# A change to a kernel

A Trainium2 kernel in Tile for eight cores. Each change is traced through the code before it is run; then its result is given, and at the end why.

## The reference

~~~python
import numpy as np
import jax
import jax.numpy as jnp
def _softmax(x, axis=-1):
    return jax.nn.softmax(x, axis=axis)
def _gelu(x):
    return jax.nn.gelu(x, approximate=True)
def _silu(x):
    return jax.nn.silu(x)
def _sigmoid(x):
    return jax.nn.sigmoid(x)
def _layernorm(x, axis=-1, eps=1e-05):
    m = jnp.mean(x, axis=axis, keepdims=True)
    v = jnp.var(x, axis=axis, keepdims=True)
    return (x - m) / jnp.sqrt(v + eps)
def _scatter_add(tgt, idx, src, axis=0):
    return tgt.at[idx].add(src)
def _segment_sum(src, seg, n):
    return jax.ops.segment_sum(src, seg, n)
kernel_name = 'mk_xattn_ffn_d1_seqx_r2_7ed6f2'
def setup_float32(seed: int=0):
    np.random.seed(seed)
    _w = jnp.asarray
    def _rec_inputs():
        import jax
        import jax.numpy as jnp
        _rk = jax.random.key(0)
        x = -0.0002928 + 1 * jax.random.normal(jax.random.fold_in(_rk, 1), (16, 224, 512), jnp.float32)
        _lenS = 224 - jax.random.randint(jax.random.fold_in(_rk, 7), (16,), 0, max(1, 224 // 4) + 1, jnp.int32)
        _lenS2 = 750 - jax.random.randint(jax.random.fold_in(_rk, 8), (16,), 0, max(1, 750 // 4) + 1, jnp.int32)
        _ctx_1024P = jax.random.normal(jax.random.fold_in(_rk, 11), (16, 16, 512), jnp.float32)
        _ctx_1024c = jax.random.dirichlet(jax.random.fold_in(_rk, 511), 0.3 * jnp.ones((16,), jnp.float32), (16, 750))
        _ctx_1024t = jnp.einsum('bsk,bkd->bsd', _ctx_1024c, _ctx_1024P)
        _ctx_1024t = _ctx_1024t * jax.lax.rsqrt(jnp.mean(jnp.square(_ctx_1024t)) + 1e-12) * 0.953939
        ctx_1024 = -1.39393e-06 + 0.999914 * (_ctx_1024t + 0.3 * jax.random.normal(jax.random.fold_in(_rk, 611), (16, 750, 512), jnp.float32))
        return (x, ctx_1024)
    x, ctx_1024 = _rec_inputs()
    def _L0_xattn_setup():
        import jax, jax.numpy as jnp
        import numpy as np
        EMBED_DIM = 512
        NUM_HEADS = 16
        HEAD_DIM = EMBED_DIM // NUM_HEADS
        key = jax.random.key(0)
        ks = jax.random.split(key, 7)
        B, S, E = (2, 1024, EMBED_DIM)
        bound = float(np.sqrt(6.0 / (E + E)))
        mkw = lambda k: jax.random.uniform(k, (E, E), jnp.float32, -bound, bound)
        return {'query': jax.random.normal(ks[0], (B, S, E), jnp.float32), 'key': jax.random.normal(ks[1], (B, S, E), jnp.float32), 'value': jax.random.normal(ks[2], (B, S, E), jnp.float32), 'Wq': mkw(ks[3]), 'Wk': mkw(ks[4]), 'Wv': mkw(ks[5]), 'Wo': mkw(ks[6])}
    _L0_xattn_all = _L0_xattn_setup()
    _L0_xattn_in = {k: v for k, v in _L0_xattn_all.items() if k in ('Wq', 'Wk', 'Wv', 'Wo')}
    del _L0_xattn_all
    def _L0_ffn_setup():
        import jax, jax.numpy as jnp
        import numpy as np
        HIDDEN = 512
        FF = 2048
        N_EXPERTS = 8
        CAP_FACTOR = 1.0
        B, S = (4, 1024)
        STD = 0.02
        def _gelu(x):
            return x * 0.5 * (1.0 + jax.lax.erf(x / 1.41421))
        key = jax.random.key(0)
        ks = jax.random.split(key, 6)
        x = jax.random.normal(ks[0], (B, S, HIDDEN), dtype=jnp.float32)
        W_sw = jax.random.normal(ks[1], (HIDDEN, N_EXPERTS), dtype=jnp.float32) * STD
        b_sw = jnp.zeros((N_EXPERTS,), dtype=jnp.float32)
        W1 = jax.random.normal(ks[2], (N_EXPERTS, HIDDEN, FF), dtype=jnp.float32) * STD
        b1 = jnp.zeros((N_EXPERTS, FF), dtype=jnp.float32)
        W2 = jax.random.normal(ks[3], (N_EXPERTS, FF, HIDDEN), dtype=jnp.float32) * STD
        b2 = jnp.zeros((N_EXPERTS, HIDDEN), dtype=jnp.float32)
        return {'x': x, 'W_sw': W_sw, 'b_sw': b_sw, 'W1': W1, 'b1': b1, 'W2': W2, 'b2': b2}
    _L0_ffn_all = _L0_ffn_setup()
    _L0_ffn_in = {k: v for k, v in _L0_ffn_all.items() if k in ('W_sw', 'b_sw', 'W1', 'b1', 'W2', 'b2')}
    del _L0_ffn_all
    return {'x': x, 'ctx_1024': ctx_1024, 'L0_xattn_Wq': _L0_xattn_in['Wq'], 'L0_xattn_Wk': _L0_xattn_in['Wk'], 'L0_xattn_Wv': _L0_xattn_in['Wv'], 'L0_xattn_Wo': _L0_xattn_in['Wo'], 'L0_ffn_W_sw': _L0_ffn_in['W_sw'], 'L0_ffn_b_sw': _L0_ffn_in['b_sw'], 'L0_ffn_W1': _L0_ffn_in['W1'], 'L0_ffn_b1': _L0_ffn_in['b1'], 'L0_ffn_W2': _L0_ffn_in['W2'], 'L0_ffn_b2': _L0_ffn_in['b2']}
def reference_float32(x, ctx_1024, L0_xattn_Wq, L0_xattn_Wk, L0_xattn_Wv, L0_xattn_Wo, L0_ffn_W_sw, L0_ffn_b_sw, L0_ffn_W1, L0_ffn_b1, L0_ffn_W2, L0_ffn_b2):
    import jax
    import jax.numpy as jnp
    def _L0_xattn_ref(query, key, value, Wq, Wk, Wv, Wo):
        import jax, jax.numpy as jnp
        import numpy as np
        EMBED_DIM = 512
        NUM_HEADS = 16
        HEAD_DIM = EMBED_DIM // NUM_HEADS
        B, L, E = query.shape
        H, D = (NUM_HEADS, HEAD_DIM)
        scale = D ** (-0.5)
        q = (query @ Wq.T).reshape(B, L, H, D) * scale
        k = (key @ Wk.T).reshape(B, -1, H, D)
        v = (value @ Wv.T).reshape(B, -1, H, D)
        scores = jax.nn.sigmoid(jnp.einsum('blhd,bshd->bhls', q, k))
        o = jnp.einsum('bhls,bshd->blhd', scores, v).reshape(B, L, E)
        return o @ Wo.T
    def _L0_ffn_ref(x, W_sw, b_sw, W1, b1, W2, b2):
        import jax, jax.numpy as jnp
        import numpy as np
        HIDDEN = 512
        FF = 2048
        N_EXPERTS = 8
        CAP_FACTOR = 1.0
        B, S = (4, 1024)
        STD = 0.02
        def _gelu(x):
            return x * 0.5 * (1.0 + jax.lax.erf(x / 1.41421))
        Bb, Ss, D = x.shape
        T = Bb * Ss
        E = W1.shape[0]
        capacity = int(CAP_FACTOR * T / E)
        xf = x.reshape(T, D)
        logits = xf @ W_sw + b_sw
        probs = jax.nn.softmax(logits, axis=-1)
        pmax = jnp.max(probs, axis=-1)
        routes = jnp.argmax(probs, axis=-1)
        factor = pmax / jax.lax.stop_gradient(pmax)
        xs = xf * factor[:, None]
        onehot = jax.nn.one_hot(routes, E, dtype=jnp.int32)
        pos = jnp.cumsum(onehot, axis=0) - 1
        pos_tok = jnp.take_along_axis(pos, routes[:, None], axis=1)[:, 0]
        keep = pos_tok < capacity
        pos_safe = jnp.where(keep, pos_tok, capacity)
        buf = jnp.zeros((E, capacity + 1, D), dtype=xs.dtype)
        buf = buf.at[routes, pos_safe].set(xs)
        buf = buf[:, :capacity]
        h = _gelu(jnp.einsum('ecd,edf->ecf', buf, W1) + b1[:, None, :])
        expert_out = jnp.einsum('ecf,efd->ecd', h, W2) + b2[:, None, :]
        gathered = expert_out[routes, jnp.minimum(pos_tok, capacity - 1)]
        final = jnp.where(keep[:, None], gathered, xs)
        return final.reshape(Bb, Ss, D)
    x = x + _L0_xattn_ref(_layernorm(x, axis=-1), ctx_1024, ctx_1024, L0_xattn_Wq, L0_xattn_Wk, L0_xattn_Wv, L0_xattn_Wo)
    x = x + _L0_ffn_ref(_layernorm(x, axis=-1), L0_ffn_W_sw, L0_ffn_b_sw, L0_ffn_W1, L0_ffn_b1, L0_ffn_W2, L0_ffn_b2)
    return x
_drawn_inputs = setup_float32
def setup_float32(seed=0):
    import zlib
    import numpy as np
    out = dict(_drawn_inputs(seed))
    spreads = {'L0_ffn_b_sw': (0.0, 0.8), 'L0_ffn_b1': (0.0, 2.0), 'L0_ffn_b2': (0.0, 2.0)}
    factors = {'L0_ffn_W_sw': 8.0, 'L0_ffn_W1': 8.0, 'L0_ffn_W2': 8.0}
    for name, (base, spread) in spreads.items():
        noise = np.random.default_rng([zlib.crc32(name.encode()), seed]).standard_normal(out[name].shape)
        drawn = base * np.exp(spread * noise) if base else spread * noise
        out[name] = jnp.asarray(drawn.astype(out[name].dtype))
    for name, factor in factors.items():
        out[name] = (out[name] * factor).astype(out[name].dtype)
    return out
def setup_inputs():
    return {k: jnp.asarray(v).astype(jnp.bfloat16) for k, v in setup_float32(0).items()}
def reference(**inputs):
    out = reference_float32(**{k: v.astype(jnp.float32) for k, v in inputs.items()})
    return jax.tree.map(lambda v: v.astype(jnp.bfloat16), out)
~~~

## The kernel

This version passes the check below.

~~~python
import concourse.bass as bass
from concourse import mybir
from concourse.replica_groups import get_cc_xor_peer_info
BF = mybir.dt.bfloat16
F32 = mybir.dt.float32
I32 = mybir.dt.int32
U32 = mybir.dt.uint32
ACT = mybir.ActivationFunctionType
ALU = mybir.AluOpType
ENG = mybir.EngineType
R8 = ("core_a", "core_b", "hbm")
D = 512
NB = 2
L = 224
ST = 6
SK = 125
TT = 4
TP = 112
NT = 32
FF = 2048
E = 8
DW = D // 2
ROW = DW + 2
BIG = 8192.0
UN = (128, 128, 128, 64)
TILES = [(u, h) for u in range(4) for h in range(UN[u] // 64)]
NQ = len(TILES)
GROUPS = [list(range(8))]
def input_shard_spec():
    return {
        "x": (R8, None, None),
        "ctx_1024": (R8, None, None),
        "L0_ffn_W1": (R8, None, None),
        "L0_ffn_b1": (R8, None),
        "L0_ffn_W2": (R8, None, None),
        "L0_ffn_b2": (R8, None),
    }
def kernel(tc, ins, outs):
    nc = tc.nc
    out = outs[0].rearrange("b l d -> (b l) d")
    x = ins["x"].rearrange("b l d -> (b l) d")
    ctx = ins["ctx_1024"].rearrange("b s d -> (b s) d")
    wd = {n: ins["L0_xattn_W" + n] for n in "kqvo"}
    wsw = ins["L0_ffn_W_sw"]
    bsw = ins["L0_ffn_b_sw"]
    w1 = ins["L0_ffn_W1"].rearrange("e d f -> (e d) f")
    b1 = ins["L0_ffn_b1"].rearrange("e f -> (e f)")
    w2 = ins["L0_ffn_W2"].rearrange("e f d -> (e f) d")
    b2 = ins["L0_ffn_b2"]
    xr = nc.dram_tensor("xr", [E, TT, TP, ROW], I32)
    with (
        tc.sbuf_pool(name="const", bufs=1) as cp,
        tc.sbuf_pool(name="work", bufs=3) as wp,
        tc.psum_pool(name="ps_big", bufs=3) as pb,
        tc.psum_pool(name="ps_small", bufs=2) as psm,
    ):
        rcnt = cp.tile([2 * E, E], BF, name="rcnt")
        ridx = cp.tile([128, E, 4], F32, name="ridx")
        idx_all = cp.tile([128, E, 4], I32, name="idx_all")
        y0_all = cp.tile([TP, E, 2, D], BF, name="y0_all")
        rows_all = [cp.tile([128, E // 2, D], BF, name="rows_all%d" % q) for q in range(NQ)]
        with (
            tc.collective(
                replica_groups=GROUPS,
                shared_outs=[xr[:, :, :, :], rcnt[:], ridx[:], idx_all[:], y0_all[:]] + [r[:] for r in rows_all],
                sems=7 + NQ,
            ) as cc,
            tc.manual_schedule(engines={ENG.PE, ENG.Activation, ENG.DVE, ENG.Pool}),
        ):
            _body(tc, nc, cc, cp, wp, pb, psm, out, x, ctx, wd, wsw, bsw, w1, b1, w2, b2, xr, rcnt, ridx, idx_all, y0_all, rows_all)
def _body(tc, nc, cc, cp, wp, pb, psm, out, x, ctx, wd, wsw, bsw, w1, b1, w2, b2, xr, rcnt, ridx, idx_all, y0_all, rows_all):
    V, S, P, G = nc.vector, nc.scalar, nc.tensor, nc.gpsimd
    pid = nc.vector.partition_id()
    pid_sp = nc.sync.partition_id()
    def to_rank0(dst, src, sem, acquire):
        for arm in tc.SwitchCoreId([ENG.Pool]):
            rank = arm.logical % 8
            masks = {r: get_cc_xor_peer_info(arm.logical - rank + r, r, node_id_4=arm.node_id_4) for r in range(8)}
            to = masks[rank]
            cc.remote_dma(dst(rank), src, remote_sem=sem, pid=to.peer_pid, routing_id=to.peer_routing_id, dma_engine_mask=to.peer_dma_mask)
            if rank == 0:
                cc.wait_inc(sem, sum(m.peer_dma_mask.bit_count() for m in masks.values()), acquire=acquire)
    early_cm = tc.sbuf_pool(name="early", bufs=1)
    ep = early_cm.__enter__()
    w_sb = {n: ep.tile([128, 4, D], BF, name="w_sb_" + n) for n in "kqv"}
    wv_ = {n: wd[n].rearrange("(m p) i -> p m i", p=128) for n in "kqvo"}
    ctx_sb = [ep.tile([SK, ST, D], BF, name="ctx_sb%d" % b, tag="ctx_sb") for b in range(1)]
    ctx_v = ctx.rearrange("(b p t) d -> p b t d", b=NB, t=ST)
    x_sb = cp.tile([TP, TT, D], BF, name="x_sb")
    x_v = x.rearrange("(j p) d -> p j d", p=TP)
    nc.sync.dma_start(out=w_sb["k"][:, 0], in_=wv_["k"][:, 0])
    nc.scalar.dma_start(out=x_sb[:, 0:2], in_=x_v[:, 0:2])
    nc.sync.dma_start(out=ctx_sb[0][:], in_=ctx_v[:, 0])
    nc.scalar.dma_start(out=w_sb["q"][:, 0], in_=wv_["q"][:, 0])
    nc.sync.dma_start(out=w_sb["v"][:], in_=wv_["v"])
    nc.sync.dma_start(out=w_sb["k"][:, 1:], in_=wv_["k"][:, 1:])
    nc.sync.dma_start(out=w_sb["q"][:, 1:], in_=wv_["q"][:, 1:])
    nc.sync.dma_start(out=x_sb[:, 2:4], in_=x_v[:, 2:4])
    wsw_sb = cp.tile([128, 4, E], BF, name="wsw_sb")
    nc.sync.dma_start(out=wsw_sb[:], in_=wsw.rearrange("(k p) e -> p k e", p=128))
    bsw_sb = cp.tile([TP, E], BF, name="bsw_sb")
    nc.sync.dma_start(out=bsw_sb[:], in_=bsw[:].partition_broadcast(TP))
    b1_sb = cp.tile([16, 128], BF, name="b1_sb")
    nc.sync.dma_start(out=b1_sb[:], in_=b1.rearrange("(t p) -> t p", p=128))
    b2_sb = cp.tile([128, D], BF, name="b2_sb")
    nc.sync.dma_start(out=b2_sb[:], in_=b2[0, :].partition_broadcast(128))
    w1_sb = cp.tile([128, 4, FF], BF, name="w1_sb")
    nc.sync.dma_start(out=w1_sb[:], in_=w1.rearrange("(k p) f -> p k f", p=128))
    w2_sb = cp.tile([128, 16, D], BF, name="w2_sb")
    nc.sync.dma_start(out=w2_sb[:], in_=w2.rearrange("(k p) d -> p k d", p=128))
    ident = cp.tile([128, 128], BF, name="ident")
    ones = cp.tile([128, 128], BF, name="ones")
    G.memset(ones[:], 1.0)
    G.affine_select(out=ident[:], in_=ones[:], pattern=[[1, 128]], compare_op=ALU.is_equal, fill=0.0, base=0, channel_multiplier=-1)
    mhalf = cp.tile([128, 1], F32, name="mhalf")
    G.memset(mhalf[:], -0.5)
    tri = cp.tile([128, 128], BF, name="tri")
    G.affine_select(out=tri[:], in_=ones[:], pattern=[[1, 128]], compare_op=ALU.is_ge, fill=0.0, base=0, channel_multiplier=-1)
    warm = cp.tile([1, 1], F32, name="warm")
    S.activation(out=warm[:], in_=mhalf[:1], func=ACT.Sigmoid)
    def late_consts():
        c = {}
        c["iota_e"] = cp.tile([TP, E], U32, name="iota_e")
        G.iota(c["iota_e"][:], pattern=[[1, E]], base=0, channel_multiplier=0)
        c["iota_s"] = cp.tile([TP, 448], BF, name="iota_s")
        G.iota(c["iota_s"][:], pattern=[[1, 448]], base=-224, channel_multiplier=0, allow_small_or_imprecise_dtypes=True)
        c["zero"] = cp.tile([128, 4 * 2 * E], BF, name="zero")
        G.memset(c["zero"][:], 0.0)
        c["row_p"] = cp.tile([TP, 1], F32, name="row_p")
        G.iota(c["row_p"][:], pattern=[[0, 1]], base=0, channel_multiplier=1, allow_small_or_imprecise_dtypes=True)
        tab = cp.tile([TP, NT], F32, name="tab")
        G.iota(tab[:], pattern=[[TP, NT]], base=TP, channel_multiplier=0, allow_small_or_imprecise_dtypes=True)
        c["row_t"] = cp.tile([TP, TT], F32, name="row_t")
        V.tensor_copy(out=c["row_t"][:], in_=tab[:, bass.ds(pid * TT, TT)])
        low = cp.tile([2 * E, E], BF, name="low")
        G.memset(low[:], 1.0)
        G.affine_select(out=low[:], in_=low[:], pattern=[[2, E]], compare_op=ALU.is_ge, fill=0.0, base=-1, channel_multiplier=-1)
        c["lower"] = cp.tile([2 * E, TP], BF, name="lower")
        V.tensor_copy(out=c["lower"][:], in_=low[:, bass.ds(pid, 1)].to_broadcast([2 * E, TP]))
        c["pick"] = cp.tile([TP, 2, 2], BF, name="pick")
        G.memset(c["pick"][:], 0.0)
        for h in range(2):
            G.memset(c["pick"][:, h, h:h + 1], 1.0)
        for g in xg:
            G.memset(g[:], 0)
        for q in range(NQ):
            G.memset(rows_all[q][:].rearrange("p r d -> p (r d)").bitcast(F32), 0.0)
        return c
    xg = [cp.tile([128, ROW], I32, name="xg%d" % u) for u in range(4)]
    wT = {n: cp.tile([128, 4, D], BF, name="wT_" + n) for n in "kqvo"}
    ctxT = ep.tile([128, 4, NB, ST, SK], BF, name="ctxT")
    xnT = cp.tile([128, 4, TT, TP], BF, name="xnT")
    kT = ep.tile([128, 4, NB, ST, SK], BF, name="kT")
    v_sb = ep.tile([SK, NB, ST, D], BF, name="v_sb")
    qT = cp.tile([128, 4, NB, L], BF, name="qT")
    oT = cp.tile([128, 4, NB, L], BF, name="oT")
    def copy_v(o, i):
        V.tensor_copy(out=o, in_=i)
    def copy_s(o, i):
        S.copy(out=o, in_=i)
    def copy_g(o, i):
        G.tensor_copy(out=o, in_=i)
    def small(shape, dt, name):
        return psm.tile(shape, dt, name=name, tag="small")
    def big(shape, dt, name):
        return pb.tile(shape, dt, name=name, tag="big")
    def transpose_w(n, m, alloc=small, cp_=copy_v):
        ps = alloc([128, 4, 128], BF, "ps_t")
        for i in range(4):
            P.transpose(ps[:, i], w_sb[n][:, m, i * 128:(i + 1) * 128], ident[:])
        cp_(wT[n][:, :, m * 128:(m + 1) * 128], ps[:])
    def transpose_ctx(b, i, alloc=small, cp_=copy_v):
        ps = alloc([128, 6, 128], BF, "ps_t")
        for t in range(ST):
            P.transpose(ps[:, t, :SK], ctx_sb[b][:, t, i * 128:(i + 1) * 128], ident[:SK, :SK])
        cp_(ctxT[:, i, b], ps[:, :, :SK])
    def ln_stats(src, n, nm):
        st = wp.tile([128, 6], F32, name="st_" + nm, tag="st", bufs=4)
        V.bn_stats(out=st[:n], in_=src)
        mv = wp.tile([128, 2], F32, name="mv_" + nm, tag="mv", bufs=4)
        V.bn_aggr(out=mv[:n], in_=st[:n])
        ve = wp.tile([128, 1], F32, name="ve_" + nm, tag="ve", bufs=4)
        V.tensor_scalar(out=ve[:n], in0=mv[:n, 1:2], scalar1=1e-5, scalar2=None, op0=ALU.add)
        rs = wp.tile([128, 1], F32, name="rs_" + nm, tag="rs", bufs=4)
        G.tensor_tensor(out=rs[:n], in0=ve[:n], in1=mhalf[:n], op=ALU.pow)
        return mv, ve, rs
    def transpose_rows(dst, src, n, alloc=small, cp_=copy_v):
        ps = alloc([128, 4, 128], BF, "ps_r")
        for i in range(4):
            P.transpose(ps[:, i, :n], src[:, i * 128:(i + 1) * 128], ident[:n, :n])
        cp_(dst, ps[:, :, :n])
    xln = {}
    def x_stats(j):
        xln[j] = ln_stats(x_sb[:, j], TP, "x")
    def x_norm(j):
        mv, _, rs = xln.pop(j)
        xn = wp.tile([TP, D], BF, name="xn", tag="row", bufs=3)
        V.tensor_scalar(out=xn[:], in0=x_sb[:, j], scalar1=mv[:TP, 0:1], scalar2=rs[:TP], op0=ALU.subtract, op1=ALU.mult)
        xln[j] = xn
    def x_t(j, alloc=small, cp_=copy_v):
        transpose_rows(xnT[:, :, j, :], xln.pop(j), TP, alloc, cp_)
    def proj_k(b, m, hf, alloc=small, cp_=copy_v):
        ps = alloc([128, 3 * SK], F32, "ps_k")
        for i in range(4):
            P.matmul(ps[:], lhsT=wT["k"][:, i, m * 128:(m + 1) * 128], rhs=ctxT[:, i, b, hf * 3:hf * 3 + 3, :], start=(i == 0), stop=(i == 3))
        cp_(kT[:, m, b, hf * 3:hf * 3 + 3, :], ps[:])
    def proj_v(b, t, alloc=small):
        ps = alloc([SK, D], F32, "ps_v")
        for i in range(4):
            P.matmul(ps[:], lhsT=ctxT[:, i, b, t, :], rhs=wT["v"][:, i, :], start=(i == 0), stop=(i == 3))
        copy_v(v_sb[:, b, t, :], ps[:])
    def proj_q(m, b, alloc=small, cp_=copy_v):
        ps = alloc([128, L], F32, "ps_q")
        for i in range(4):
            P.matmul(ps[:], lhsT=wT["q"][:, i, m * 128:(m + 1) * 128], rhs=xnT[:, i, 2 * b:2 * b + 2, :], start=(i == 0), stop=(i == 3))
        cp_(qT[:, m, b], ps[:])
    pts = {}
    def scores(g):
        b, m, tp = g // 12, (g % 12) // 3, g % 3
        scs = [big([SK, 2, 512], F32, "sc") for _ in range(2)]
        for t2 in range(2):
            for hh in range(4):
                P.matmul(
                    scs[hh // 2][:, hh % 2, t2 * L:(t2 + 1) * L],
                    lhsT=kT[hh * 32:(hh + 1) * 32, m, b, tp * 2 + t2, :],
                    rhs=qT[hh * 32:(hh + 1) * 32, m, b, :],
                    start=True, stop=True,
                )
        pts[g] = []
        for hp in range(2):
            pt = wp.tile([SK, 2, 2, L], BF, name="pt", bufs=12)
            S.activation(out=pt[:].rearrange("p a b l -> p a (b l)"), in_=scs[hp][:, :, :2 * L], func=ACT.Sigmoid, scale=32.0 ** -0.5)
            pts[g].append(pt)
    o_ps = {}
    def av(g, alloc=small):
        b, m, tp = g // 12, (g % 12) // 3, g % 3
        if tp == 0:
            o_ps[0] = alloc([128, L], F32, "o_ps")
        for t2 in range(2):
            t = tp * 2 + t2
            for hh in range(4):
                P.matmul(
                    o_ps[0][hh * 32:(hh + 1) * 32, :],
                    lhsT=v_sb[:, b, t, m * 128 + hh * 32:m * 128 + (hh + 1) * 32],
                    rhs=pts[g][hh // 2][:, hh % 2, t2, :],
                    start=(t == 0), stop=(t == ST - 1),
                )
        del pts[g]
        if tp == 2:
            copy_v(oT[:, m, b, :], o_ps[0][:])
    x1f = cp.tile([TP, 2, D], F32, name="x1f")
    xrow = cp.tile([TP, TT, ROW], I32, name="xrow")
    onehot = cp.tile([TP, TT, E], BF, name="onehot")
    y0 = cp.tile([TP, 2, D], BF, name="y0")
    csum = cp.tile([TP, E], F32, name="csum")
    K = {}
    def router_consts():
        ps = small([TP, E], F32, "ps_c")
        for i in range(4):
            P.matmul(ps[:], lhsT=ones[:, :TP], rhs=wsw_sb[:, i, :], start=(i == 0), stop=(i == 3))
        copy_v(csum[:], ps[:])
    class Half:
        def __init__(self, b):
            self.b = b
            self.x1b = [wp.tile([TP, D], BF, name="x1b", tag="row", bufs=3) for _ in range(2)]
            self.x1T = [wp.tile([128, 4, TP], BF, name="x1T", bufs=2) for _ in range(2)]
            self.mv = cp.tile([TP, 2, 2], F32, name="mv%d" % b)
            self.st = cp.tile([TP, 2, 6], F32, name="st%d" % b)
            self.x1 = [None, None]
        def wo(self, lh, ps, m0, m1):
            if m0 == 0:
                P.matmul(ps, lhsT=ident[:TP, :TP], rhs=x_sb[:, 2 * self.b + lh], start=True, stop=False)
            for m in range(m0, m1):
                P.matmul(ps, lhsT=oT[:, m, self.b, lh * TP:(lh + 1) * TP], rhs=wT["o"][:, m, :], start=False, stop=(m == 3))
        def stats(self, lh, src):
            V.bn_stats(out=self.st[:, lh], in_=src)
        def scales_a(self):
            b, mv = self.b, self.mv
            for lh in range(2):
                V.bn_aggr(out=mv[:, lh], in_=self.st[:, lh])
            self.ve = cp.tile([TP, 2], F32, name="ve%d" % b)
            V.tensor_scalar(out=self.ve[:], in0=mv[:, :, 1], scalar1=1e-5, scalar2=None, op0=ALU.add)
            self.rs = cp.tile([TP, 2], F32, name="rs%d" % b)
            G.tensor_tensor(out=self.rs[:], in0=self.ve[:], in1=mhalf[:TP, 0:1].to_broadcast([TP, 2]), op=ALU.pow)
        def scales_b(self):
            b, mv = self.b, self.mv
            meta = xrow[:, 2 * b:2 * b + 2, DW:].bitcast(F32)
            V.tensor_copy(out=meta[:, :, 1], in_=mv[:, :, 0])
            t0 = cp.tile([TP, 2, E], F32, name="t0%d" % b)
            V.tensor_tensor(out=t0[:], in0=csum[:].unsqueeze(1).to_broadcast([TP, 2, E]), in1=mv[:, :, 0:1].to_broadcast([TP, 2, E]), op=ALU.mult)
            V.tensor_tensor(out=meta[:, :, 0], in0=self.ve[:], in1=self.rs[:], op=ALU.mult)
            t1 = cp.tile([TP, 2, E], F32, name="t1%d" % b)
            V.tensor_tensor(out=t1[:], in0=bsw_sb[:].unsqueeze(1).to_broadcast([TP, 2, E]), in1=meta[:, :, 0:1].to_broadcast([TP, 2, E]), op=ALU.mult)
            self.off = cp.tile([TP, 2, E], F32, name="off%d" % b)
            V.tensor_tensor(out=self.off[:], in0=t0[:], in1=t1[:], op=ALU.subtract)
            self.nmr = cp.tile([TP, 2], F32, name="nmr%d" % b)
            V.scalar_tensor_tensor(out=self.nmr[:], in0=mv[:, :, 0], scalar=-1.0, in1=self.rs[:], op0=ALU.mult, op1=ALU.mult)
            self.rs1 = cp.tile([TP, 2], F32, name="rs1%d" % b)
            V.tensor_scalar(out=self.rs1[:], in0=self.rs[:], scalar1=1.0, scalar2=None, op0=ALU.add)
        def norm(self, lh, src, on_act, plus_x):
            dst = y0[:, lh] if plus_x else xrow[:, 2 * self.b + lh, :DW].bitcast(BF)
            scale = (self.rs1 if plus_x else self.rs)[:, lh:lh + 1]
            if on_act:
                S.activation(out=dst, in_=src, func=ACT.Identity, bias=self.nmr[:, lh:lh + 1], scale=scale)
            else:
                G.tensor_scalar(out=dst, in0=src, scalar1=scale, scalar2=self.nmr[:, lh:lh + 1], op0=ALU.mult, op1=ALU.add)
        def transposes(self, lh, alloc, cp_):
            transpose_rows(self.x1T[lh][:], self.x1b[lh], TP, alloc, cp_)
        def logits(self, alloc=small):
            lps = alloc([TP, 2, E], F32, "lps")
            for lh in range(2):
                for i in range(4):
                    P.matmul(lps[:, lh], lhsT=self.x1T[lh][:, i, :], rhs=wsw_sb[:, i, :], start=(i == 0), stop=(i == 3))
            lg = cp.tile([TP, 2, E], F32, name="lg%d" % self.b)
            V.tensor_tensor(out=lg[:], in0=lps[:], in1=self.off[:], op=ALU.subtract)
            mx = cp.tile([TP, 2, 8], F32, name="mx%d" % self.b)
            ix = cp.tile([TP, 2, 8], U32, name="ix%d" % self.b)
            for lh in range(2):
                V.max(out=mx[:, lh], in_=lg[:, lh])
            for lh in range(2):
                V.max_index(out=ix[:, lh], in_max=mx[:, lh], in_values=lg[:, lh])
            V.tensor_tensor(out=onehot[:, 2 * self.b:2 * self.b + 2], in0=K["iota_e"][:].unsqueeze(1).to_broadcast([TP, 2, E]), in1=ix[:, :, 0:1].to_broadcast([TP, 2, E]), op=ALU.is_equal)
        def send(self, lh):
            j = 2 * self.b + lh
            cc.remote_dma_broadcast_einops(xr[:, j], xrow[:, j], remote_sem=cc.sems[self.b], repeat="R p d -> S R p d")
    halves = [None, None]
    def fin0_a(lh):
        if lh == 0:
            halves[0] = Half(0)
        hf = halves[0]
        ps = small([TP, D], F32, "ps_wo")
        hf.wo(lh, ps[:], 0, 4)
        copy_v(x1f[:, lh], ps[:])
        copy_g(hf.x1b[lh][:], x1f[:, lh])
        hf.stats(lh, x1f[:, lh])
    def fin0_b():
        hf = halves[0]
        hf.scales_b()
        for lh in range(2):
            hf.norm(lh, x1f[:, lh], False, True)
        baseline(0)
        for lh in range(2):
            hf.norm(lh, x1f[:, lh], False, False)
            hf.send(lh)
    def baseline(h):
        to_rank0(lambda r: y0_all[:, r], y0[:], cc.sems[5 + NQ + h], [y0_all[:]])
        dst = out.rearrange("(c h j p) d -> h j p c d", c=E, h=NB, j=2)[h]
        for j in range(2):
            for c in (0, 4):
                nc.sync.dma_start(out=dst[j, :, c:c + 4], in_=y0_all[:, c:c + 4, j], cond=(pid_sp == 0))
    def warm_pe(n):
        ps = big([128, D], F32, "ps_warm")
        for _ in range(n):
            P.matmul(ps[:], lhsT=ones[:], rhs=ones[:].unsqueeze(1).to_broadcast([128, 4, 128]), start=True, stop=True)
    warm_pe(6)
    transpose_w("k", 0, big)
    x_stats(0)
    x_stats(1)
    x_norm(0)
    x_norm(1)
    transpose_ctx(0, 0, big, copy_s)
    transpose_ctx(0, 1, big, copy_s)
    x_t(0, big, copy_v)
    x_t(1, big, copy_v)
    transpose_ctx(0, 2, big, copy_s)
    transpose_ctx(0, 3, big, copy_v)
    transpose_w("q", 0, big)
    proj_k(0, 0, 0, big, copy_s)
    proj_q(0, 0, big)
    proj_k(0, 0, 1, big, copy_s)
    ctx_sb.append(ep.tile([SK, ST, D], BF, name="ctx_sb1", tag="ctx_sb"))
    nc.sync.dma_start(out=ctx_sb[1][:], in_=ctx_v[:, 1])
    K.update(late_consts())
    def load_wo():
        w_sb["o"] = ep.tile([128, 4, D], BF, name="w_sb_o", tag="w_sb_v")
        nc.sync.dma_start(out=w_sb["o"][:], in_=wv_["o"])
    work = []
    def add(ns, due, f, first=0):
        work.append((ns, due, first, f))
    for m in range(4):
        add(240, 99, lambda m=m: transpose_w("v", m))
    add(0, 99, load_wo)
    for j in (2, 3):
        add(0, 99, lambda j=j: x_stats(j), first=j + 1)
        add(0, 99, lambda j=j: x_norm(j), first=j + 3)
    for t in range(2):
        add(1050, 99, lambda t=t: proj_v(0, t))
    for m in range(1, 4):
        due = 3 * m - 2
        add(240, due, lambda m=m: transpose_w("k", m))
        add(240, due, lambda m=m: transpose_w("q", m))
        add(770, due, lambda m=m: proj_k(0, m, 0))
        add(460, due, lambda m=m: proj_q(m, 0))
        add(770, due, lambda m=m: proj_k(0, m, 1))
        if m == 1:
            for t in range(2, 6):
                add(1050, 4, lambda t=t: proj_v(0, t))
    for i in range(4):
        add(360, 10, lambda i=i: transpose_ctx(1, i))
    for j in (2, 3):
        add(240, 10, lambda j=j: x_t(j))
    for m in range(4):
        due = 10 + 3 * m
        add(770, due, lambda m=m: proj_k(1, m, 0))
        add(460, due, lambda m=m: proj_q(m, 1))
        add(770, due, lambda m=m: proj_k(1, m, 1))
        if m == 0:
            for mm in range(4):
                add(240, 99, lambda mm=mm: transpose_w("o", mm))
            add(60, 99, router_consts)
            for lh in range(2):
                add(1300, 12, lambda lh=lh: fin0_a(lh), first=12)
            add(0, 13, lambda: halves[0].scales_a(), first=13)
            add(0, 14, fin0_b, first=14)
            for t in range(6):
                add(1050, 14, lambda t=t: proj_v(1, t))
        if m == 1:
            for lh in range(2):
                add(240, 15, lambda lh=lh: halves[0].transposes(lh, small, copy_v), first=15)
            add(200, 16, lambda: halves[0].logits(), first=16)
    def release():
        V.memset(y0_all[:, :, :, 0:1], 0.0)
        for r in rows_all:
            V.memset(r[:, 0, 0:1], 0.0)
    add(0, 99, release, first=22)
    n_slots = 24
    todo = []
    for g in range(n_slots):
        if g == n_slots - 1:
            while todo[0] < 21:
                av(todo.pop(0))
            h1 = Half(1)
            wps = [small([TP, 512], F32, "wps") for _ in range(2)]
            for lh in range(2):
                h1.wo(lh, wps[lh][:], 0, 3)
        scores(g)
        todo.append(g)
        if g == n_slots - 1:
            break
        if g >= 5 and len(todo) > 3:
            for _ in range(3):
                av(todo.pop(0))
        left = sum(w[0] for w in work)
        budget = left / max(1, n_slots - 2 - g)
        used = 0
        while work:
            k = next((k for k, w in enumerate(work) if w[1] <= g or g == n_slots - 2), None)
            if k is None and used < budget:
                k = next((k for k, w in enumerate(work) if w[2] <= g), None)
            if k is None:
                break
            ns, due, first, f = work.pop(k)
            f()
            used += ns
    assert not work
    warm_pe(4)
    for q in todo:
        av(q, big)
    for lh in range(2):
        h1.wo(lh, wps[lh][:], 3, 4)
    S.activation(out=warm[:], in_=mhalf[:1], func=ACT.Gelu)
    early_cm.__exit__(None, None, None)
    late_cm = tc.sbuf_pool(name="late", bufs=2, reuse_waits="tile")
    lp = late_cm.__enter__()
    for lh in range(2):
        copy_s(h1.x1b[lh][:], wps[lh][:])
        h1.stats(lh, wps[lh][:])
    h1.scales_a()
    for lh in range(2):
        h1.transposes(lh, big, copy_v)
    h1.scales_b()
    h1.logits(big)
    for lh in range(2):
        h1.norm(lh, wps[lh][:], True, False)
    for lh in range(2):
        h1.norm(lh, wps[lh][:], True, True)
    cnt_ps = big([2, E], F32, "cnt_ps")
    for j in range(TT):
        P.matmul(cnt_ps[:], lhsT=K["pick"][:, j // 2, :], rhs=onehot[:, j, :], start=(j == 0), stop=(j == TT - 1))
    cnt = cp.tile([2, E], BF, name="cnt")
    copy_v(cnt[:], cnt_ps[:])
    cc.remote_dma_broadcast_einops(rcnt[:], cnt[:], remote_sem=cc.sems[2], repeat="R h e -> S (R h) e")
    h1.send(0)
    h1.send(1)
    rh = cp.tile([TP, TT, 2, E], BF, name="rh")
    V.tensor_tensor(out=rh[:, :, 0], in0=onehot[:], in1=K["row_t"][:].unsqueeze(2).to_broadcast([TP, TT, E]), op=ALU.mult)
    V.tensor_tensor(out=rh[:, :, 1], in0=onehot[:], in1=K["row_p"][:].unsqueeze(2).to_broadcast([TP, TT, E]), op=ALU.mult)
    cps = big([TP, TT, E], F32, "cps")
    P.matmul(cps[:], lhsT=tri[:TP, :TP], rhs=onehot[:], start=True, stop=False)
    for j in range(1, TT):
        P.matmul(cps[:, j:, :], lhsT=ones[:TP, :TP], rhs=onehot[:, j - 1:j, :].to_broadcast([TP, TT - j, E]), start=False, stop=False)
    cc.wait_inc(cc.sems[2], 16, acquire=[rcnt[:]])
    P.matmul(cps[:], lhsT=K["lower"][:], rhs=rcnt[:].unsqueeze(1).to_broadcast([2 * E, TT, E]), start=False, stop=True)
    ips = big([128, 4, 2, E], F32, "ips")
    P.matmul(ips[:], lhsT=ones[:], rhs=K["zero"][:], start=True, stop=False)
    u = cp.tile([TP, TT, E], F32, name="u")
    V.scalar_tensor_tensor(out=u[:], in0=cps[:], scalar=-225.0, in1=onehot[:], op0=ALU.add, op1=ALU.mult)
    pos = cp.tile([TP, TT], F32, name="pos")
    V.tensor_reduce(out=pos[:], in_=u[:], axis=mybir.AxisListType.X, op=ALU.add)
    for j in range(TT):
        oh = lp.tile([TP, 448], BF, name="oh", bufs=4)
        V.tensor_scalar(out=oh[:], in0=K["iota_s"][:], scalar1=pos[:, j:j + 1], scalar2=None, op0=ALU.is_equal)
        for u in range(4):
            P.matmul(ips[:UN[u], u], lhsT=oh[:, 128 * u:128 * u + UN[u]], rhs=rh[:, j], start=False, stop=False)
    P.matmul(ips[:], lhsT=ones[:], rhs=K["zero"][:], start=False, stop=True)
    mhi = cp.tile([128, 4, E], F32, name="mhi")
    V.tensor_copy(out=mhi[:], in_=ips[:, :, 0])
    midx = cp.tile([128, E, 4], F32, name="midx")
    V.tensor_tensor(out=midx[:].rearrange("p e q -> p q e"), in0=ips[:, :, 1], in1=mhi[:], op=ALU.add)
    warm_pe(16)
    cc.remote_dma_broadcast_einops(ridx[:], midx[:], remote_sem=cc.sems[3], rearrange="R p S q -> S p R q")
    cc.wait_inc(cc.sems[3], 16, acquire=[ridx[:]])
    ia = cp.tile([128, 4], F32, name="ia")
    V.tensor_reduce(out=ia[:], in_=ridx[:].rearrange("p r q -> p q r"), axis=mybir.AxisListType.X, op=ALU.add)
    idx = cp.tile([128, 4], I32, name="idx")
    V.tensor_scalar(out=idx[:], in0=ia[:], scalar1=-float(TP), scalar2=None, op0=ALU.add)
    cc.wait_inc(cc.sems[0], 32, acquire=[xr[:, 0:2]])
    cc.wait_inc(cc.sems[1], 32, acquire=[xr[:, 2:4]])
    xr_rows = xr.rearrange("c j p d -> (c j p) d")
    for u in range(4):
        G.indirect_dma_start(
            out=xg[u][:UN[u]], out_offset=None, in_=xr_rows,
            in_offset=bass.IndirectOffsetOnAxis(ap=idx[:UN[u], u:u + 1].bitcast(U32), axis=0),
            bounds_check=E * TT * TP - 1, oob_is_err=False,
        )
    baseline(1)
    cc.remote_dma_broadcast_einops(idx_all[:], idx[:], remote_sem=cc.sems[4], repeat="R p q -> S p R q")
    cc.wait_inc(cc.sems[4], 16, acquire=[idx_all[:]])
    pair = cp.tile([128, E // 2, 4, 2], I32, name="pair")
    for r in range(2):
        for h in range(2):
            G.tensor_copy(out=pair[64 * r:64 * r + 64, :, :, h], in_=idx_all[64 * h:64 * h + 64, r::2])
    b1T = cp.tile([128, 16], F32, name="b1T")
    b1ps = small([128, 16], BF, "b1ps")
    P.transpose(b1ps[:], b1_sb[:], ident[:16, :16])
    copy_v(b1T[:], b1ps[:])
    b1_row = lp.tile([1, FF], BF, name="b1_row", bufs=1)
    nc.sync.dma_start(out=b1_row[:], in_=b1[:].unsqueeze(0))
    hTs, x1g, gTs = {}, {}, {}
    def ffn_pre(u):
        n = UN[u]
        gT = lp.tile([128, 4, 128], BF, name="gT")
        transpose_rows(gT[:, :, :n], xg[u][:n, :DW].bitcast(BF), n)
        gTs[u] = gT
        mt = xg[u][:, DW:].bitcast(F32)
        xq = lp.tile([128, D], F32, name="xq")
        V.tensor_scalar(out=xq[:n], in0=xg[u][:n, :DW].bitcast(BF), scalar1=mt[:n, 0:1], scalar2=mt[:n, 1:2], op0=ALU.mult, op1=ALU.add)
        V.tensor_tensor(out=xq[:n], in0=xq[:n], in1=b2_sb[:n], op=ALU.add)
        x1g[u] = xq
    def ffn_in(u, part=None):
        gT = gTs[u]
        if part in (0, None):
            hTs[u] = lp.tile([128, 16, 128], BF, name="hT")
        hT = hTs[u]
        if UN[u] == 128:
            for f in range(16) if part is None else range(8 * part, 8 * part + 8):
                ps = big([128, 128], F32, "ps_h")
                for i in range(4):
                    P.matmul(ps[:], lhsT=w1_sb[:, i, f * 128:(f + 1) * 128], rhs=gT[:, i], start=(i == 0), stop=(i == 3))
                S.activation(out=hT[:, f], in_=ps[:], func=ACT.Gelu, bias=b1T[:, f:f + 1])
        else:
            n = UN[u]
            ps = big([128, 8, 64], F32, "ps_h")
            for f in range(8 * part, 8 * part + 8):
                P.matmul(ps[:, f % 8], lhsT=b1_row[:, f * 128:(f + 1) * 128], rhs=ones[:1, :n], start=True, stop=False)
                for i in range(4):
                    P.matmul(ps[:, f % 8], lhsT=w1_sb[:, i, f * 128:(f + 1) * 128], rhs=gT[:, i, :n], start=False, stop=(i == 3))
            S.activation(out=hT[:, 8 * part:8 * part + 8, :n], in_=ps[:], func=ACT.Gelu)
    def ffn_out(t):
        u, r0 = TILES[t][0], 64 * TILES[t][1]
        ps = small([128, D], F32, "ps_y")
        yq = lp.tile([64, D], BF, name="yq", bufs=4)
        for f in range(16):
            for c in range(2):
                P.matmul(ps[64 * c:64 * c + 64, :256], lhsT=hTs[u][:, f, r0:r0 + 64], rhs=w2_sb[:, f, 256 * c:256 * c + 256], start=(f == 0), stop=(f == 15))
        for c in range(2):
            V.tensor_tensor(out=yq[:, 256 * c:256 * c + 256], in0=ps[64 * c:64 * c + 64, :256], in1=x1g[u][r0:r0 + 64, 256 * c:256 * c + 256], op=ALU.add)
        to_rank0(lambda r: rows_all[t][64 * (r % 2):64 * (r % 2) + 64, r // 2], yq[:], cc.sems[5 + t], [rows_all[t][:]])
    def scatter(t):
        u, h = TILES[t]
        for i in range(E // 2):
            ins_ = G.indirect_dma_start(
                out=out, out_offset=bass.IndirectOffsetOnAxis(ap=pair[:, i, u, h:h + 1].bitcast(U32), axis=0),
                in_=rows_all[t][:, i, :], in_offset=None,
                bounds_check=E * TT * TP - 1, oob_is_err=False,
            )
            if scattered:
                tc.declare_no_dep(ins_.ins, group="scatter", reason="scattered rows are disjoint")
            tc.add_to_no_dep_group("scatter", ins_.ins)
            scattered.append(ins_)
    scattered = []
    ffn_pre(0)
    ffn_in(0)
    for t in range(NQ):
        u, h = TILES[t]
        if h == 0 and u < 3:
            ffn_pre(u + 1)
        ffn_out(t)
        scatter(t)
        if u < 3:
            ffn_in(u + 1, h)
    late_cm.__exit__(None, None, None)
~~~

## The check

Each version is built for the chip and then run in the instruction-level simulator with its race detector on. The run must end, and the outputs must be finite and agree with the reference within bounds. A version can fail by a data race, a semaphore race, a deadlock, NaN or inf, wrong values, a read of memory that it has not written, or a refusal by the build. The simulator fills memory that was never written with NaN and refuses most reads of bytes that still belong to an earlier tile. Tile gives a tile its slot at its first write; tiles of one tag take their slots in the order in which the code first writes them, while other ready work may be reordered; a deadlock over slots is found when the kernel is built.

## Change 1, to the kernel above

~~~diff
--- before.py
+++ after.py
@@ -22,9 +22,9 @@
 DW = D // 2
 ROW = DW + 2
 BIG = 8192.0
-UN = (128, 128, 128, 64)
-TILES = [(u, h) for u in range(4) for h in range(UN[u] // 64)]
-NQ = len(TILES)
+CN = (128, 128, 128, 64)
+UN = (128, 192, 128)
+NQ = 7
 GROUPS = [list(range(8))]
 def input_shard_spec():
     return {
@@ -501,7 +501,7 @@
         oh = lp.tile([TP, 448], BF, name="oh", bufs=4)
         V.tensor_scalar(out=oh[:], in0=K["iota_s"][:], scalar1=pos[:, j:j + 1], scalar2=None, op0=ALU.is_equal)
         for u in range(4):
-            P.matmul(ips[:UN[u], u], lhsT=oh[:, 128 * u:128 * u + UN[u]], rhs=rh[:, j], start=False, stop=False)
+            P.matmul(ips[:CN[u], u], lhsT=oh[:, 128 * u:128 * u + CN[u]], rhs=rh[:, j], start=False, stop=False)
     P.matmul(ips[:], lhsT=ones[:], rhs=K["zero"][:], start=False, stop=True)
     mhi = cp.tile([128, 4, E], F32, name="mhi")
     V.tensor_copy(out=mhi[:], in_=ips[:, :, 0])
@@ -519,8 +519,8 @@
     xr_rows = xr.rearrange("c j p d -> (c j p) d")
     for u in range(4):
         G.indirect_dma_start(
-            out=xg[u][:UN[u]], out_offset=None, in_=xr_rows,
-            in_offset=bass.IndirectOffsetOnAxis(ap=idx[:UN[u], u:u + 1].bitcast(U32), axis=0),
+            out=xg[u][:CN[u]], out_offset=None, in_=xr_rows,
+            in_offset=bass.IndirectOffsetOnAxis(ap=idx[:CN[u], u:u + 1].bitcast(U32), axis=0),
             bounds_check=E * TT * TP - 1, oob_is_err=False,
         )
     baseline(1)
@@ -534,53 +534,46 @@
     b1ps = small([128, 16], BF, "b1ps")
     P.transpose(b1ps[:], b1_sb[:], ident[:16, :16])
     copy_v(b1T[:], b1ps[:])
-    b1_row = lp.tile([1, FF], BF, name="b1_row", bufs=1)
-    nc.sync.dma_start(out=b1_row[:], in_=b1[:].unsqueeze(0))
-    hTs, x1g, gTs = {}, {}, {}
-    def ffn_pre(u):
-        n = UN[u]
-        gT = lp.tile([128, 4, 128], BF, name="gT")
-        transpose_rows(gT[:, :, :n], xg[u][:n, :DW].bitcast(BF), n)
-        gTs[u] = gT
-        mt = xg[u][:, DW:].bitcast(F32)
-        xq = lp.tile([128, D], F32, name="xq")
-        V.tensor_scalar(out=xq[:n], in0=xg[u][:n, :DW].bitcast(BF), scalar1=mt[:n, 0:1], scalar2=mt[:n, 1:2], op0=ALU.mult, op1=ALU.add)
+    gT = [lp.tile([128, 4, UN[u]], BF, name="gT%d" % u, bufs=1) for u in range(3)]
+    hT = [lp.tile([128, 16, UN[u]], BF, name="hT%d" % u, bufs=1) for u in range(3)]
+    x1g = {}
+    def ffn_pre(c):
+        n = CN[c]
+        ps = small([128, 4, 128], BF, "ps_r")
+        for i in range(4):
+            P.transpose(ps[:, i, :n], xg[c][:n, :DW].bitcast(BF)[:, i * 128:(i + 1) * 128], ident[:n, :n])
+        for u in range(3):
+            s0 = sum(UN[:u])
+            lo, hi = max(s0, 128 * c), min(s0 + UN[u], 128 * c + n)
+            if lo < hi:
+                copy_v(gT[u][:, :, lo - s0:hi - s0], ps[:, :, lo - 128 * c:hi - 128 * c])
+        mt = xg[c][:, DW:].bitcast(F32)
+        xq = lp.tile([128, D], F32, name="xq", bufs=3)
+        V.tensor_scalar(out=xq[:n], in0=xg[c][:n, :DW].bitcast(BF), scalar1=mt[:n, 0:1], scalar2=mt[:n, 1:2], op0=ALU.mult, op1=ALU.add)
         V.tensor_tensor(out=xq[:n], in0=xq[:n], in1=b2_sb[:n], op=ALU.add)
-        x1g[u] = xq
-    def ffn_in(u, part=None):
-        gT = gTs[u]
-        if part in (0, None):
-            hTs[u] = lp.tile([128, 16, 128], BF, name="hT")
-        hT = hTs[u]
-        if UN[u] == 128:
-            for f in range(16) if part is None else range(8 * part, 8 * part + 8):
-                ps = big([128, 128], F32, "ps_h")
-                for i in range(4):
-                    P.matmul(ps[:], lhsT=w1_sb[:, i, f * 128:(f + 1) * 128], rhs=gT[:, i], start=(i == 0), stop=(i == 3))
-                S.activation(out=hT[:, f], in_=ps[:], func=ACT.Gelu, bias=b1T[:, f:f + 1])
-        else:
-            n = UN[u]
-            ps = big([128, 8, 64], F32, "ps_h")
-            for f in range(8 * part, 8 * part + 8):
-                P.matmul(ps[:, f % 8], lhsT=b1_row[:, f * 128:(f + 1) * 128], rhs=ones[:1, :n], start=True, stop=False)
-                for i in range(4):
-                    P.matmul(ps[:, f % 8], lhsT=w1_sb[:, i, f * 128:(f + 1) * 128], rhs=gT[:, i, :n], start=False, stop=(i == 3))
-            S.activation(out=hT[:, 8 * part:8 * part + 8, :n], in_=ps[:], func=ACT.Gelu)
+        x1g[c] = xq
+    def ffn_in(u, f0, f1):
+        for f in range(f0, f1):
+            ps = big([128, UN[u]], F32, "ps_h")
+            for i in range(4):
+                P.matmul(ps[:], lhsT=w1_sb[:, i, f * 128:(f + 1) * 128], rhs=gT[u][:, i], start=(i == 0), stop=(i == 3))
+            S.activation(out=hT[u][:, f], in_=ps[:], func=ACT.Gelu, bias=b1T[:, f:f + 1])
     def ffn_out(t):
-        u, r0 = TILES[t][0], 64 * TILES[t][1]
+        u = next(u for u in range(3) if 64 * t < sum(UN[:u + 1]))
+        s0 = 64 * t - sum(UN[:u])
+        c, r0 = t // 2, 64 * (t % 2)
         ps = small([128, D], F32, "ps_y")
         yq = lp.tile([64, D], BF, name="yq", bufs=4)
         for f in range(16):
             for c in range(2):
-                P.matmul(ps[64 * c:64 * c + 64, :256], lhsT=hTs[u][:, f, r0:r0 + 64], rhs=w2_sb[:, f, 256 * c:256 * c + 256], start=(f == 0), stop=(f == 15))
+                P.matmul(ps[64 * c:64 * c + 64, :256], lhsT=hT[u][:, f, s0:s0 + 64], rhs=w2_sb[:, f, 256 * c:256 * c + 256], start=(f == 0), stop=(f == 15))
         for c in range(2):
-            V.tensor_tensor(out=yq[:, 256 * c:256 * c + 256], in0=ps[64 * c:64 * c + 64, :256], in1=x1g[u][r0:r0 + 64, 256 * c:256 * c + 256], op=ALU.add)
+            V.tensor_tensor(out=yq[:, 256 * c:256 * c + 256], in0=ps[64 * c:64 * c + 64, :256], in1=x1g[c][r0:r0 + 64, 256 * c:256 * c + 256], op=ALU.add)
         to_rank0(lambda r: rows_all[t][64 * (r % 2):64 * (r % 2) + 64, r // 2], yq[:], cc.sems[5 + t], [rows_all[t][:]])
     def scatter(t):
-        u, h = TILES[t]
         for i in range(E // 2):
             ins_ = G.indirect_dma_start(
-                out=out, out_offset=bass.IndirectOffsetOnAxis(ap=pair[:, i, u, h:h + 1].bitcast(U32), axis=0),
+                out=out, out_offset=bass.IndirectOffsetOnAxis(ap=pair[:, i, t // 2, t % 2:t % 2 + 1].bitcast(U32), axis=0),
                 in_=rows_all[t][:, i, :], in_offset=None,
                 bounds_check=E * TT * TP - 1, oob_is_err=False,
             )
@@ -589,14 +582,24 @@
             tc.add_to_no_dep_group("scatter", ins_.ins)
             scattered.append(ins_)
     scattered = []
-    ffn_pre(0)
-    ffn_in(0)
-    for t in range(NQ):
-        u, h = TILES[t]
-        if h == 0 and u < 3:
-            ffn_pre(u + 1)
+    def finish(t):
         ffn_out(t)
         scatter(t)
-        if u < 3:
-            ffn_in(u + 1, h)
+    ffn_pre(0)
+    ffn_in(0, 0, 16)
+    ffn_pre(1)
+    ffn_pre(2)
+    finish(0)
+    ffn_in(1, 0, 8)
+    finish(1)
+    ffn_in(1, 8, 16)
+    ffn_pre(3)
+    finish(2)
+    ffn_in(2, 0, 4)
+    finish(3)
+    ffn_in(2, 4, 10)
+    finish(4)
+    ffn_in(2, 10, 16)
+    finish(5)
+    finish(6)
     late_cm.__exit__(None, None, None)
~~~

### Trace

1. Hunks in order.
- Constants: `UN` becomes `(128, 192, 128)` (column groups), `CN = (128, 128, 128, 64)` takes the row chunks, `TILES` goes, `NQ = 7` is a literal.
- Routing matmul into `ips` and gather into `xg`: `UN` is replaced by `CN`.
- `b1_row` and its DMA go. `gT` and `hT` become three tiles each, with `bufs=1` and separate names.
- `ffn_pre(c)`: transposes of a chunk, copies split over `gT[u]`, and `xq` with `bufs=3` kept as `x1g[c]`.
- `ffn_in(u, f0, f1)`: PSUM tag "big", tile [128, UN[u]] F32, Gelu into `hT[u]`.
- `ffn_out(t)`: new `u`, `s0`, `c`, `r0`; matmuls into tag "small", adds into `yq`, the send on `cc.sems[5 + t]`.
- `scatter(t)`: `pair[:, i, t // 2, t % 2:...]`.
- Tail: an explicit sequence of `ffn_pre`, `ffn_in` and `finish`.

2. Constants. The old `TILES` had 2+2+2+1 = 7 entries, so `NQ = 7` keeps `sems=7 + NQ` at 14 and `rows_all` at 7. The highest index is `cc.sems[5 + NQ + h]` with h = 1, which is 13. The old tuple order was (0,0),(0,1),(1,0)...(3,0), which is t // 2, t % 2, so the `scatter` index is unchanged in value. This closes.

3. Is `UN` left anywhere with its old meaning? The `ips[:CN[u], u]` matmul, the gather's `out` and its `idx` all use `CN`, for four chunks of 128, 128, 128 and 64. These are the old numbers. The remaining uses of `UN` are in the new FFN code with `range(3)`. This closes.

4. `b1_row`. Its reader was only the old 64-wide branch, which is removed with it. The bias now comes from `b1T[:, f:f + 1]` for every group, and `copy_v(b1T[:], b1ps[:])` precedes the FFN. No wait is orphaned.

5. Column split in `ffn_pre`. Groups start at 0, 128, 320 and end at 128, 320, 448.
- c = 0: `gT[0][0:128]`.
- c = 1: lo 128, hi 256, giving `gT[1][0:128]`.
- c = 2: for u = 1, lo 256, hi 320, giving `gT[1][128:192]` from ps columns 0:64; for u = 2, lo 320, hi 384, giving `gT[2][0:64]` from ps columns 64:128.
- c = 3: n = 64, lo 384, hi 448, giving `gT[2][64:128]` from ps columns 0:64.
Every column is written once. `ffn_in(1, ...)` follows `ffn_pre(2)` and `ffn_in(2, ...)` follows `ffn_pre(3)`, so each reader has written operands.

6. `ffn_in` shapes. The widest PSUM tile is 192 × 4 = 768 bytes, inside one 2 KiB bank; the Trainium skill's PSUM page limits one matmul output to one bank. Each group opens with `start=(i == 0)` and closes at i = 3 in its own tile. f ranges: u = 0 takes 0–16; u = 1 takes 0–8 and 8–16; u = 2 takes 0–4, 4–10 and 10–16. All 16 slices of each `hT` exist before `finish(0)`, `finish(2)` and `finish(5)` respectively. This closes.

7. Space in "late", bytes per partition: `gT` 448 × 4 × 2 = 3584, `hT` 16 × 448 × 2 = 14336, `xq` 3 × 2048 = 6144, `yq` 4 × 1024 = 4096, `oh` 4 × 896 = 3584; sum 31744. The closed "early" pool held `w_sb` 12288, `ctx_sb` 6144, `ctxT` 12000, `kT` 12000, `v_sb` 12288, which is 54720. The late tiles are smaller than the space that pool gave back.

8. `ffn_out` indices. t = 0, 1 give u = 0 with s0 = 0, 64. t = 2, 3, 4 give u = 1 with s0 = 0, 64, 128. t = 5, 6 give u = 2 with s0 = 0, 64. The generator's own `u` has its own scope. The `hT[u][:, f, s0:s0 + 64]` slices are right.

9. Which chunk does the residual come from? `c, r0 = t // 2, 64 * (t % 2)` sets the chunk in `c`. Then `for c in range(2):` inside the matmul loop rebinds the same local, and the add loop is again `for c in range(2):` with `in1=x1g[c][r0:r0 + 64, 256 * c:256 * c + 256]`. The chunk value is lost before any use. For every t the two adds read `x1g[0]` columns 0:256 and `x1g[1]` columns 256:512.
- t = 0: c = 0 is right by accident; c = 1 takes rows of chunk 1 for the right half.
- t = 4: wanted `x1g[2]` twice, gets `x1g[0]` and `x1g[1]`.
- t = 6: wanted `x1g[3]`, gets the same two.
`x1g[2]` and `x1g[3]` are never read. Values would therefore be wrong, if the run got that far.

10. Does the run get that far? The `xq` tag has three slots and four tiles. `ffn_pre(0)`, `ffn_pre(1)` and `ffn_pre(2)` fill slots 0, 1, 2. With the chunk read as named, `x1g[0]` would have its last reader in `finish(1)`, which precedes `ffn_pre(3)`, and the fourth tile could take slot 0. With the reads of step 9, `x1g[0]` is also read by the c = 0 adds of `finish(2)` through `finish(6)`.

11. Order on the vector engine. The body runs under `tc.manual_schedule(engines={ENG.PE, ENG.Activation, ENG.DVE, ENG.Pool})`, so DVE instructions keep the order written. The tail has `ffn_in(1, 8, 16)`, `ffn_pre(3)`, `finish(2)`. In `ffn_pre(3)` the `V.tensor_scalar(out=xq[:n], ...)` is the first write of the fourth `xq` and asks for a slot. Tile's release of a tile depends on all of its accessors. Slot 0 waits for the `finish(6)` add; slot 1 waits likewise, since `x1g[1]` is read by the c = 1 adds through `finish(6)`.

12. Could slot 2 serve instead? `x1g[2]` has no reader after its own two writes in `ffn_pre(2)`, so its release depends only on `V.tensor_scalar` and `V.tensor_tensor` there, both long before. If slots come from a free pool rather than by strict rotation, the fourth tile could take slot 2, and no wait on slot 0 arises. The Tile description says slots are allocated "from free pool", with wait conditions otherwise. So the deadlock of step 11 holds only under rotation, while a free slot 2 lets the kernel continue.

13. Which holds? `bufs=3` with one tag shares three slots, and release is per tile; nothing printed says that the oldest must be the one reused. On the free-pool reading, slot 2 is vacant at `ffn_pre(3)`: `xq` of chunk 2 has seen its last access. The fourth `xq` is written there, disturbing neither `x1g[0]` nor `x1g[1]`, and the build goes through. On a rotating reading, the DVE write waits for a DVE add behind it, and the build reports a cycle.

14. Size of the value error under the free pool. `xq` is the reconstructed row plus `b2`, with the row of order one and `b2` drawn with spread 2.0. `b2` is per column and is the same for all rows, so it stays right; the token's own residual is replaced by another token's in half or all columns. Rows t = 0, 1 keep 256 columns, t = 2, 3 keep the other 256, t = 4, 5, 6 none. That is an error of order one in most kept rows, against an output that includes expert terms from weights enlarged by 8. Gelu outputs times `w2` over 2048 terms are larger, so the relative error may be modest, yet it covers most routed rows.

15. Remaining places. The sends keep one semaphore per t and the same `rows_all` slices, and `release` is untouched. `yq` has four slots and one tile per t, as before. PSUM tags "small" and "big" keep their tile order in program order, each tile read before the next reuse is needed.

16. Weighing. The rebinding of `c` is certain and harms every schedule. It leads either to a slot deadlock at build (rotation, steps 10–11) or to wrong residual values (free slot 2, steps 12 and 14). The build comes first if the slots rotate: first writes of one tag are taken in code order, which suits a ring where the fourth tile follows the first. The description naming a free pool points to the other branch. No printed line settles the slot choice, but the per-tile release and the free pool favour completion. The forecast is wrong values, with the deadlock as the main alternative.

Verdict before the run: it gives wrong values (chance of passing: 3 in 100).

### Result

The version gave wrong values.

~~~text
AssertionError: relative error 7.848870e-01 > 2e-2
assert 0.784886952847821 < 0.02
~~~

## Trying a fix

Step 9 of the trace found this fault: `for c in range(2):` rebinds the chunk index in `c`, so the adds read `x1g[0]` and `x1g[1]` for every tile. The relative error 7.848870e-01 against 2e-2 is that wrong residual; the assertion names no line. The chunk needs its own name.

~~~diff
--- before.py
+++ after.py
@@ -562,5 +562,5 @@
         u = next(u for u in range(3) if 64 * t < sum(UN[:u + 1]))
         s0 = 64 * t - sum(UN[:u])
-        c, r0 = t // 2, 64 * (t % 2)
+        ch, r0 = t // 2, 64 * (t % 2)
         ps = small([128, D], F32, "ps_y")
         yq = lp.tile([64, D], BF, name="yq", bufs=4)
@@ -569,5 +569,5 @@
                 P.matmul(ps[64 * c:64 * c + 64, :256], lhsT=hT[u][:, f, s0:s0 + 64], rhs=w2_sb[:, f, 256 * c:256 * c + 256], start=(f == 0), stop=(f == 15))
         for c in range(2):
-            V.tensor_tensor(out=yq[:, 256 * c:256 * c + 256], in0=ps[64 * c:64 * c + 64, :256], in1=x1g[c][r0:r0 + 64, 256 * c:256 * c + 256], op=ALU.add)
+            V.tensor_tensor(out=yq[:, 256 * c:256 * c + 256], in0=ps[64 * c:64 * c + 64, :256], in1=x1g[ch][r0:r0 + 64, 256 * c:256 * c + 256], op=ALU.add)
         to_rank0(lambda r: rows_all[t][64 * (r % 2):64 * (r % 2) + 64, r // 2], yq[:], cc.sems[5 + t], [rows_all[t][:]])
     def scatter(t):
~~~

With `ch` kept apart, each tile adds the rows of its own chunk, both column halves alike. The new risk is the fourth `xq` over three slots: `x1g[0]` is last read in `finish(1)`, before `ffn_pre(3)`, so a slot is free in program order. The column splits, `hT` slices and scatter indices recount correctly. A second value fault hidden behind the first is the remaining doubt, and a small one. Chance of passing: 93 in 100.

The patched version passed the check.

The pass confirms that naming the chunk `ch` cures the fault: each tile now adds its own chunk's rows, and no order or overlap is given up. It also shows that the three `xq` slots suffice for four tiles once the chunk is read as named. The patched version was not run on a chip.

## Why change 1 failed

The deciding rule is Python scoping: a `for` target rebinds the function's own local, and the index is evaluated while the kernel is built. In the first kernel `x1g[u]` was safe, because the loops of `ffn_out` rebound only `f` and `c`. The wrong operand is built into the instruction, so a chip would add the wrong rows too.

The trace in hindsight. The forecast was right, and step 9 decided it with the true cause; the count in step 14 of which halves survive recounts correctly.

Step 14 is doubtful at "the row of order one", at "Gelu outputs times `w2` over 2048 terms are larger" and at "the relative error may be modest". The row is x plus attention without a softmax: 750 values weighted by sigmoids that average about 0.5, with a mean over keys that is not zero. An estimate, not a run, puts it well above order one and above the expert terms. So "an error of order one in most kept rows" is too small as well, and the measured relative error of about 0.785 is not modest.

Steps 11 to 13 and 16 left the slot of the fourth `xq` to a guess between rotation and a free pool. The run reached the value comparison, so no slot cycle stopped the build. The tiles `x1g[0]` and `x1g[1]` held their slots until adds that stand behind `ffn_pre(3)` in the vector engine's order, so the fourth `xq` can only have taken the slot of `x1g[2]`: the free-pool branch of step 12, inferred from the completed run. In the patched version `x1g[0]` has its last reader in `finish(1)`, before `ffn_pre(3)`, so that doubt goes with the rebinding.

To carry over. When a rewritten helper gains a local such as `c`, check that no loop in the same function rebinds that name before its use, and evaluate the index for a first, middle and last tile.
